# A change to a kernel

A Trainium2 kernel in raw Bass. Each change is traced through the code before it is run; then its result is given, and at the end why.

## The inputs

From the reference program:

~~~python
kernel_name = 'mk_xattn_ffn_d4_seqx_r8_cc85b9'
~~~

The reference program's inputs, by name, type and shape:

~~~text
x: float32 [32, 64, 128]
ctx_1024: float32 [32, 64, 128]
mask_Bx1xSxS2_ik0: int32 [32, 1, 64, 64]
L0_ffn_w1: float32 [512, 128]
L0_ffn_conv_w: float32 [512, 1, 3]
L0_ffn_conv_b: float32 [512]
L0_ffn_w2: float32 [128, 512]
L1_xattn_Wk: float32 [128, 128]
L1_xattn_Wq: float32 [128, 128]
L1_xattn_Wv: float32 [128, 128]
L1_xattn_Wu: float32 [128, 128]
L1_xattn_bu: float32 [128]
L1_ffn_Wg: float32 [128, 8]
L1_ffn_bg: float32 [8]
L1_ffn_W1: float32 [8, 128, 512]
L1_ffn_b1: float32 [8, 512]
L1_ffn_W2: float32 [8, 512, 128]
L1_ffn_b2: float32 [8, 128]
L2_xattn_Wq: float32 [16, 128, 8]
L2_xattn_Wk: float32 [16, 128, 8]
L2_xattn_Wv: float32 [16, 128, 8]
L2_xattn_Wo: float32 [128, 128]
L2_xattn_bo: float32 [128]
L2_ffn_phi: float32 [128, 64, 32]
L2_ffn_W: float32 [64, 128, 128]
L2_ffn_b: float32 [64, 128]
L3_xattn_Wq: float32 [128, 128]
L3_xattn_bq: float32 [128]
L3_xattn_Wk: float32 [128, 128]
L3_xattn_bk: float32 [128]
L3_xattn_Wv: float32 [128, 128]
L3_xattn_bv: float32 [128]
L3_xattn_Wo: float32 [128, 128]
L3_xattn_bo: float32 [128]
L3_ffn_proj_w: float32 [6, 128]
L3_ffn_anchors: float32 [6, 6]
L3_ffn_routing_temp: float32 []
L3_ffn_w1: float32 [6, 128, 64]
L3_ffn_w2: float32 [6, 64, 128]
~~~

## The kernel

This version passes the check below. Parts that the changes do not touch are left out, as marked.

~~~python
from contextlib import ExitStack
import concourse.bass as bass
from concourse import mybir
F32 = mybir.dt.float32
BF16 = mybir.dt.bfloat16
I32 = mybir.dt.int32
ALU = mybir.AluOpType
ACT = mybir.ActivationFunctionType
AX = mybir.AxisListType
B, S, D = 32, 64, 128
N = B * S
T = N // 128
G = 4
TILES = 39
# ... lines 15 to 38 left out
class Norm:
    def __init__(self, nc, core, st, name, banks, by_quarters=False):
        self.nc, self.core, self.banks, self.by_quarters = nc, core, banks, by_quarters
# ... lines 42 to 49 left out
    def variances(self, dve, g):
        dve.wait_ge(self.stats_done, 4 * g + 4)
        for t in range(4 * g, 4 * g + 4):
            last = self.nc.vector.bn_aggr(self.meanvar[:, t, :], self.stats[:, t, :])
        last.then_inc(self.var_done, 1)
    def normalise(self, dve, g):
        nc, x, xn, cols = self.nc, self.core.x, self.core.xn, slice(4 * g, 4 * g + 4)
        dve.wait_ge(self.std_done, g + 1)
        nc.vector.reciprocal(self.rstd[:, cols], self.std[:, cols]).then_inc(self.rstd_done, 1)
        dve.wait_ge(self.rstd_done, g + 1)
        nc.vector.scalar_tensor_tensor(self.shift[:, cols], self.meanvar[:, cols, 0], -1.0, self.rstd[:, cols],
                                       ALU.mult, ALU.mult).then_inc(self.shift_done, 1)
        for t in (4 * g, 4 * g + 1):
            nc.vector.tensor_scalar(xn[:, t, :], x[:, t, :], self.meanvar[:, t, 0:1], self.rstd[:, t:t + 1],
                                    ALU.subtract, ALU.mult).then_inc(self.xn_v, 1)
    def rows(self, g):
# ... lines 66 to 86 left out
    def turn(self, pe, g):
        for k in range(4):
            pe.wait_ge(self.xn_v if k < 2 else self.xn_a, 2 * g + k % 2 + 1)
            last = self.nc.tensor.transpose(self.banks[g][:, 128 * k:128 * k + 128], self.core.xn[:, 4 * g + k, :], self.core.ident[:])
        last.then_inc(self.turned_done, 1)
    def ready(self, pe, g):
        pe.wait_ge(self.xnT_a if g < G // 2 else self.xnT_v, g % 2 + 1)
class Queries:
    def __init__(self, nc, core, st, w, norm, banks, kT, own_values, values, ring):
        self.nc, self.core, self.w, self.norm, self.banks = nc, core, w, norm, banks
        self.kT, self.own_values, self.values, self.ring = kT, own_values, values, ring
        self.qT = core.xn[:].rearrange("p t d -> p (t d)")
        self.q_made, self.q_taken, self.zeroed = (st.sem(f"{w['name']}_{s}") for s in ("q_made", "q_taken", "zeroed"))
    def ask(self, pe, g):
        self.norm.ready(pe, g)
        self.nc.tensor.matmul(self.banks[g], self.w["Wq"][:], self.core.xnT[:, 512 * g:512 * g + 512], start=True, stop=True).then_inc(self.q_made, 1)
    def take_a(self, act, g):
        act.wait_ge(self.q_made, g + 1)
        self.nc.scalar.activation(self.qT[:, 512 * g:512 * g + 512], self.banks[g], ACT.Identity, bias=self.w["bq"][:, 0:1])
    def take_v(self, dve, g):
        dve.wait_ge(self.q_made, g + 1)
        self.nc.vector.tensor_scalar_add(self.qT[:, 512 * g:512 * g + 512], self.banks[g], self.w["bq"][:, 0:1])
    def lay_apart(self, pool):
        nc, T_, DK = self.nc, T, 8
        apart = self.values.rearrange("p (t m b g d) -> p t m b g d", t=T_, m=8, b=2, g=2)
        nc.gpsimd.memset(self.values, 0.0).then_inc(self.zeroed, 1)
        pool.wait_ge(self.zeroed, 1)
        for g in range(2):
            rows = slice(64 * g, 64 * g + 64)
            own = self.own_values[rows].rearrange("p (t b m d) -> p b t m d", b=2, m=8, d=DK)
            for b in range(2):
                nc.gpsimd.tensor_copy(apart[rows, :, :, b, g, :], own[:, b]).then_inc(self.zeroed, 1)
        pool.wait_ge(self.zeroed, 5)
    def clear(self, engine):
        engine.memset(self.values, 0.0).then_inc(self.zeroed, 1)
    def lay(self, g, copy):
        apart = self.values.rearrange("p (t m b g d) -> p t m b g d", t=T, m=8, b=2, g=2)
        rows = slice(64 * g, 64 * g + 64)
        own = self.own_values[rows].rearrange("p (t b m d) -> p b t m d", b=2, m=8, d=8)
        for b in range(2):
            copy(apart[rows, :, :, b, g, :], own[:, b]).then_inc(self.zeroed, 1)
    def spread(self, t):
        return spread_heads(self.nc, self.core, self.kT, self.ring[t % 4], t)
# ... lines 130 to 138 left out
        norm = Norm(nc, core, st, name, [st.ps(f"turned{i}", [128, 512])[:] for i in range(G)])
# ... lines 140 to 183 left out
def warp(nc, core):
# ... lines 185 to 187 left out
    with Step(nc, "warp") as st:
# ... lines 189 to 208 left out
        flat = lambda tile: tile.rearrange("p r s -> p (r s)")
        raw = root
        ahead, behind = slice(64, 96), slice(96, 128)
        spare = flat(dist2[:])
        after = spare[ahead, 0:W]
# ... lines 214 to 234 left out
        core.bit_meanvar = core.gates[:].rearrange("p t e -> p (t e)")[:, 0:2 * T].rearrange("p (t n) -> p t n", n=2)
# ... lines 236 to 242 left out
        sums_done, total_done, mean_done, per_mean_done = (st.sem("sums_done"), st.sem("total_done"), st.sem("mean_done"),
# ... lines 244 to 273 left out
        def _(pool):
# ... lines 275 to 296 left out
            nc.gpsimd.tensor_tensor(whole, table[ahead, R, 1:W], less, ALU.add).then_inc(whole_done, 1)
            nc.gpsimd.tensor_tensor(leaving, core.falling[ahead], slid, ALU.subtract).then_inc(meet_step, 1)
# ... lines 299 to 313 left out
        def _(act):
# ... lines 315 to 326 left out
            nc.scalar.activation(cq.rearrange("p q b k -> p b q k"), ctxT[:].rearrange("p (b q k) -> p b q k", q=4, k=16),
                                 ACT.Copy).then_inc(cq_done, 1)
# ... lines 329 to 331 left out
            for own, q, n in ((quarter(1), 3, 4), (quarter(1), 3, 0), (quarter(3), 2, None)):
                first, last = (0, 4 * S) if n == 4 else (4 * S, R * S) if n == 0 else (0, R * S)
                act.wait_ge(cost_in[q], 16)
                nc.scalar.activation(flat(mine[own])[:, first:last], flat(raw[own])[:, R * S - last:R * S - first][:, ::-1],
                                     ACT.Copy).then_inc(reversed_done, 1)
            act.wait_ge(core.loaded["l1"], core.l1["loads"])
            for g in range(G):
                act.wait_ge(part_done, 2 * g + 1)
                nc.scalar.activation(core.l1_asked[:, g, :, 1], by_head(dist_ps[0]), ACT.Copy).then_inc(v_read, 1)
# ... lines 341 to 344 left out
                nc.scalar.activation(by_head_keys[:, g], by_head(dist_ps[1]), ACT.Copy).then_inc(k_read, 1)
# ... lines 346 to 354 left out
            for g in range(G):
                act.wait_ge(keys_turned, g + 1)
                for i in range(2):
                    rows = slice(64 * i, 64 * i + 64)
# ... lines 359 to 363 left out
            nc.scalar.activation(core.biases[:, 2, :], last_bias, ACT.Copy).then_inc(bias_taken, 1)
# ... lines 365 to 374 left out
        def _(pe):
# ... lines 376 to 396 left out
            nc.tensor.matmul(total, core.ones[:], sums[:], start=True, stop=True).then_inc(total_done, 1)
# ... lines 398 to 411 left out
            def make_early(n, w):
                pe.wait_ge(core.loaded[w["name"]], w["loads"])
                of_parity = w["Wv"][:].rearrange("p (m g d) -> p g m d", g=2, d=8)
                for c in range(8):
                    if n or c >= 2:
                        pe.wait_ge(early_taken, 8 * n + c - 1)
                    bank = moved[2 + c % 2][:].rearrange("p k d -> p (k d)")
# ... lines 419 to 466 left out
        def _(dve):
# ... lines 468 to 488 left out
            dve.wait_ge(total_done, 1)
# ... lines 490 to 558 left out
            nc.vector.tensor_scalar(entries[ahead, 1, R - 1:R], meeting, -1.0, 2.0 * (S - 1), ALU.mult, ALU.add).then_inc(entered, 1)
# ... lines 560 to 596 left out
def bit_ffn(nc, core):
    H, C = 512, 4
    x, xn = core.x, core.xn
    with Step(nc, "bit") as st:
# ... lines 601 to 629 left out
        peak_done, step_done, per_done = st.sem("peak_done"), st.sem("step_done"), st.sem("per_done")
        raised_done, whole_done, scale_done = st.sem("raised_done"), st.sem("whole_done"), st.sem("scale_done")
        wholeT_done, wholeT_taken = st.sem("wholeT_done"), st.sem("wholeT_taken")
        down_done, added = st.sem("down_done"), st.sem("added")
        norm = Norm(nc, core, st, "ln2", [bank[:] for bank in up] + [turned[:].rearrange("p b s -> p (b s)")], True)
# ... lines 635 to 653 left out
        def _(pe):
# ... lines 655 to 681 left out
            def lower_tile(t):
                pe.wait_ge(wholeT_taken, t + 1)
                if t >= 2:
                    pe.wait_ge(added, t - 1)
# ... lines 686 to 718 left out
        def _(act):
            def normalise(g):
                act.wait_ge(shift_done, 2 if g else 1)
                for t in (4 * g + 2, 4 * g + 3):
                    last = nc.scalar.activation(xn[:, t, :], x[:, t, :], ACT.Identity, scale=rstd[:, t:t + 1], bias=shift[:, t:t + 1])
                last.then_inc(xn_a, 1)
            def take_in(g):
                act.wait_ge(turned_done, g + 1)
                mine = slice(8 * g, 8 * g + 8)
                nc.scalar.activation(inT[:, 1, mine, :], turned[:], ACT.Copy).then_inc(inT_done, 1)
                nc.scalar.activation(inT[:, 0, mine, 1:S], turned[:, :, 0:S - 1], ACT.Copy).then_inc(inT_done, 1)
                nc.scalar.activation(inT[:, 2, mine, 0:S - 1], turned[:, :, 1:S], ACT.Copy).then_inc(inT_done, 1)
# ... lines 731 to 735 left out
            def take_out(t):
# ... lines 737 to 739 left out
                nc.scalar.activation(wholeT[t % 2][:], wholeT_ps[t % 2][:], ACT.Copy).then_inc(wholeT_taken, 1)
# ... lines 741 to 771 left out
        def _(dve):
            def normalise(g):
                for t in (4 * g, 4 * g + 1):
                    last = nc.vector.tensor_scalar(xn[:, t, :], x[:, t, :], meanvar[:, t, 0:1], rstd[:, t:t + 1],
                                                   ALU.subtract, ALU.mult)
                last.then_inc(xn_v, 1)
# ... lines 778 to 795 left out
            def measure(t):
                dve.wait_ge(h_done, t + 1)
                own = slice(t, t + 1)
                nc.vector.tensor_reduce(peak[:, own], h[t % 3][:], AX.X, ALU.max, apply_absolute_value=True).then_inc(peak_done, 1)
                dve.wait_ge(peak_done, t + 1)
# ... lines 801 to 812 left out
            def add(t):
                dve.wait_ge(scale_done, t + 1)
                dve.wait_ge(down_done, t + 1)
                nc.vector.scalar_tensor_tensor(x[:, t, :], down[t % 2][:], scale[:, t:t + 1], x[:, t, :], ALU.mult,
                                               ALU.add).then_inc(added, 1)
# ... lines 818 to 840 left out
            for t in range(T + 3):
# ... lines 842 to 847 left out
                if t == T:
                    dve.wait_ge(added, 8)
# ... lines 850 to 853 left out
                if t == T + 1:
                    dve.wait_ge(added, 12)
# ... lines 856 to 863 left out
            dve.wait_ge(added, T)
# ... lines 865 to 874 left out
def attend(nc, core, name, score, value, output, mix_scale, spread, keys, prepared, next_norm, sets=1, loads=(), read=None,
# ... lines 876 to 879 left out
    with Step(nc, name) as st:
# ... lines 881 to 889 left out
        mix = st.ps("mix", [128, 512])
# ... lines 891 to 893 left out
        total_done, inv_done, share_done = st.sem("total_done"), st.sem("inv_done"), st.sem("share_done")
# ... lines 895 to 897 left out
        out_done, added = st.sem("out_done"), st.sem("added")
        both = [bank[:].rearrange("p n s -> p (n s)") for bank in scores]
        norm = Norm(nc, core, st, next_norm, [both[g // 2][:, 512 * (g % 2):512 * (g % 2) + 512] for g in range(G)])
# ... lines 901 to 907 left out
        def _(pool):
            def spread_keys(t):
# ... lines 910 to 915 left out
                spread(keys[t % 4], t).then_inc(keys_done, 1)
# ... lines 917 to 932 left out
        def _(pe):
# ... lines 934 to 940 left out
            def turn(t, j, done, free):
                pe.wait_ge(share_done, t + 1)
                if t:
                    pe.wait_ge(free, t)
                for k in range(4):
                    m = 4 * j + k
                    last = nc.tensor.transpose(turned[j][:, k, :], prob[t % 4][:, 2 * m:2 * m + 2, :], core.ident[:])
                last.then_inc(done, 1)
# ... lines 949 to 958 left out
            def put_out(t):
                pe.wait_ge(mixedT_done, t + 1)
                if t:
                    pe.wait_ge(added, t)
# ... lines 963 to 983 left out
            for g in range(G):
                if g == 3:
                    if not read:
                        pe.wait_ge(added, T)
                        keep_busy(nc, core, spare, 12)
                    norm.turn(pe, 3)
                if read:
                    norm.ready(pe, g)
                    read(pe, g, mix).then_inc(read_done, 1)
        @block.scalar
        def _(act):
# ... lines 995 to 1010 left out
            def take_turned(t, j, ready, done):
# ... lines 1012 to 1014 left out
                nc.scalar.activation(probT[t % 2][:, 4 * j:4 * j + 4, :], turned[j][:], ACT.Copy).then_inc(done, 1)
# ... lines 1016 to 1043 left out
        def _(dve):
# ... lines 1045 to 1053 left out
            def sum_up(t):
                dve.wait_ge(prob_done, t + 1)
                nc.vector.tensor_reduce(total[t % 2][:], prob[t % 4][:], AX.X, ALU.add).then_inc(total_done, 1)
            def invert(t):
                dve.wait_ge(total_done, t + 1)
# ... lines 1059 to 1061 left out
            def add(t):
                dve.wait_ge(out_done, t + 1)
                nc.vector.tensor_tensor(core.x[:, t, :], out[:, 0:128], core.x[:, t, :], ALU.add).then_inc(added, 1)
            for i in R:
# ... lines 1066 to 1079 left out
                if i == T + 1:
                    dve.wait_ge(added, 12)
# ... lines 1082 to 1089 left out
                if i == T + 3:
                    norm.normalise(dve, 1)
                    norm.normalise(dve, 2)
                    dve.wait_ge(added, 15)
                    for t in range(12, 15):
                        norm.statistics(t)
            dve.wait_ge(added, T)
# ... lines 1097 to 1149 left out
def choose_two(nc, st, dve, act_half, done, logits, first, weights, E):
# ... lines 1151 to 1159 left out
    for i, src in enumerate((logits, rest)):
# ... lines 1161 to 1164 left out
        nc.vector.tensor_tensor(equal[:], equal[:], first, ALU.mult).then_inc(step, 1)
# ... lines 1166 to 1191 left out
    core.moe_w1, core.moe_w2 = room("w1", [128, E, F]), room("w2", [128, E, C * D])
    core.sums = room("sums", [128, 2, 128], BF16)
    core.count, core.block_no, core.lane, core.spare_row = room("count", [128, 128]), room("block_no", [128, 2 * T]), room("lane", [128, 1]), room("spare_row", [128, TILES])
    core.moe_in = life.enter_context(nc.semaphore("moe_in"))
# ... lines 1196 to 1198 left out
def moe(nc, core):
    E, F, C, M = 8, 512, 4, 2 * T
    a, x, xn, xnT = core.a, core.x, core.xn, core.xnT
# ... lines 1202 to 1204 left out
    with Step(nc, "expert") as st:
# ... lines 1206 to 1216 left out
        rows = tables[:, 128 * M:128 * M + 2 * TILES * M].rearrange("p (m v j) -> p m v j", m=M, v=2)
# ... lines 1218 to 1245 left out
        flat = lambda bank: bank[:].rearrange("p c s -> p (c s)")
        norm = Norm(nc, core, st, "ln4", [up[0][:], up[1][:], flat(turned[0]), flat(turned[1])])
        values, ring = core.l1_keys[:].rearrange("p g j h k q -> p (g j h k q)"), core.l1_values[:].rearrange("p b q i k -> p (b q i k)")
        core.l2_values, core.l2_ring = values, [ring[:, 1024 * n:1024 * n + 1024] for n in range(4)]
        core.l2_queries = queries = Queries(nc, core, st, core.l2, norm, [bank[:] for bank in moved + down], core.early[:, 0:N],
                                            core.early[:, N:2 * N], values, core.l2_ring)
# ... lines 1252 to 1263 left out
        def _(sp):
            for g in range(G):
                sp.dma_start(rows_dram.rearrange("(t p) d -> p t d", p=128)[:, 4 * g:4 * g + 4, :], xn[:, 4 * g:4 * g + 4, :]).then_inc(stored, 16)
# ... lines 1267 to 1271 left out
        def _(pool):
# ... lines 1273 to 1288 left out
            queries.spread(0).then_inc(first_keys, 1)
# ... lines 1290 to 1292 left out
            pool.wait_ge(queries.zeroed, 1)
            queries.lay(1, nc.gpsimd.tensor_copy)
            pool.wait_ge(queries.zeroed, 5)
        @block.tensor
        def _(pe):
            def turn_taken(i):
# ... lines 1299 to 1340 left out
            experts = []
# ... lines 1342 to 1387 left out
        def _(act):
# ... lines 1389 to 1400 left out
            def take_hidden(i):
# ... lines 1402 to 1404 left out
                nc.scalar.activation(hiddenT[i % 2], turned[i % 2][:], ACT.Copy).then_inc(hiddenT_done, 1)
            def prepare_side(n):
# ... lines 1407 to 1409 left out
                nc.scalar.activation(side(k, t), core.ident[:], ACT.Copy, scale=share[:, 3 - k, t:t + 1]).then_inc(side_done, 1)
# ... lines 1411 to 1418 left out
            act.wait_ge(queries.zeroed, 1)
# ... lines 1420 to 1434 left out
        def _(dve):
# ... lines 1436 to 1441 left out
            first = core.first8[:].unsqueeze(1).broadcast_to([128, T, E])
# ... lines 1443 to 1494 left out
            experts = {}
# ... lines 1496 to 1512 left out
            def give(i):
# ... lines 1514 to 1516 left out
                nc.vector.tensor_tensor(given[i % RING], down[i % 2][:, 0:D],
                                        b2[:, bass.ds(experts[i], 1), :].rearrange("p e d -> p (e d)"), ALU.add).then_inc(given_done, 1)
# ... lines 1519 to 1552 left out
def head_attention(nc, core, name, w, masked, queries, next_norm, **read):
    qT, values = queries.qT, queries.values.rearrange("p (t m w) -> p t m w", t=T, m=8)
    def score(out, keys, t):
        keys = keys.rearrange("p (a b s) -> p a b s", a=8, b=2)
        for r in range(2):
            rows = slice(64 * r, 64 * r + 64)
# ... lines 1559 to 1577 left out
def l3_attention(nc, core):
    E = 6
# ... lines 1580 to 1588 left out
    head_attention(nc, core, "l3", core.l3, False, core.l3_queries, "ln7", read=code_group, on_act=take_codes)
def soft_moe(nc, core):
    a = core.a
    I, SC, P4 = 8, 256, 4
    with Step(nc, "soft") as st:
# ... lines 1594 to 1596 left out
        spread = [core.l3_ring[:].rearrange("p (t s) -> p t s", t=T), st.sb("spread1", [128, T, SC])]
# ... lines 1598 to 1606 left out
        slots = [st.sb(f"slots{n}", [128, 2, 2, SC]) for n in range(3)]
        outs = [st.sb(f"outs{n}", [128, 2, 2, 2, D]) for n in range(3)]
        acc = st.sb("acc", [128, T, D])
        own = st.sb("own", [128, I, T])
        neg = st.sb("neg", [128, I, T])
        gap = st.sb("gap", [128, I, T])
        scale = st.sb("scale", [128, I, T])
        sums = st.sb("sums", [128, I, T])
        token = st.sb("token", [128, 3, T])
        slot_ps = [st.ps(f"slot_ps{h}", [128, 2, SC]) for h in range(2)]
        turn_ps = [st.ps(f"turn_ps{n}", [128, 2, 2, 128]) for n in range(2)]
        expert_ps = [st.ps(f"expert_ps{c}", [128, 2, 2, D]) for c in range(2)]
        mix_ps = st.ps("mix_ps", [128, 4, D])
        swap_ps = st.ps("swap_ps", [128, 2, SC])
        W_in = [st.sem(f"W_in{p}") for p in range(2)]
        logit_done, logit_taken = st.sem("logit_done"), st.sem("logit_taken")
        high_step, tall_done, tall_swapped, peak_done = (st.sem("high_step"), st.sem("tall_done"), st.sem("tall_swapped"),
                                                         st.sem("peak_done"))
# ... lines 1625 to 1627 left out
        total_done, inv_done, share_done = st.sem("total_done"), st.sem("inv_done"), st.sem("share_done")
        turn_done, turn_taken = st.sem("turn_done"), st.sem("turn_taken")
        slot_done, slot_taken = st.sem("slot_done"), st.sem("slot_taken")
        expert_done, expert_taken = st.sem("expert_done"), st.sem("expert_taken")
        mix_done, added = st.sem("mix_done"), st.sem("added")
        token_step, put_done = st.sem("token_step"), st.sem("put_done")
        flat = lambda bank: bank[:].rearrange("p a b -> p (a b)")
# ... lines 1635 to 1645 stand in the diff
                if i >= 2:
                    sp.wait_ge(expert_done, 16 * (i - 1))
                    sp.wait_ge(expert_taken, 16 * (i - 1))
# ... lines 1649 to 1652 left out
        def _(pe):
            def logits(j, k):
# ... lines 1655 to 1658 left out
                elif j >= 2:
                    pe.wait_ge(slot_taken, 8 * (j - 1))
                elif j == 1:
                    pe.wait_ge(logit_taken, 8)
                for tt in range(2):
                    t = 2 * k + tt
                    last = nc.tensor.matmul(slot_ps[k % 2][:, tt, :], core.xnT[:, 128 * t:128 * t + 128],
                                            phi[:, 2 * j:2 * j + 2, :], start=True, stop=True)
                last.then_inc(logit_done, 1)
            def swap_tall(j):
# ... lines 1669 to 1684 stand in the diff
                                                   core.ident[:])
                last.then_inc(turn_done, 1)
# ... lines 1687 to 1694 stand in the diff
                        pe.wait_ge(high_step, 7 * i + 14)
                for tt in range(2):
# ... lines 1697 to 1703 stand in the diff
                u = 8 * i + g
                if g == 0 and c == 0:
                    pe.wait_ge(W_in[i % 2], 64 * (i // 2 + 1))
                pe.wait_ge(slot_taken, u + 1)
                if u:
                    pe.wait_ge(expert_taken, 2 * u - 1 + c)
                for h in range(2):
                    for tt in range(2):
                        for j in range(4):
                            last = nc.tensor.matmul(expert_ps[c][32 * j:32 * j + 32, h, tt, :],
                                                    slots[u % 3][:, h, tt, 128 * c + 32 * j:128 * c + 32 * j + 32],
                                                    W[i % 2][:, 4 * c + j, :], start=True, stop=True, tile_position=(0, 32 * j))
                last.then_inc(expert_done, 1)
            def mix(i, g):
# ... lines 1718 to 1729 stand in the diff
            pe.wait_ge(core.loaded["phi"], 16)
            pe.wait_ge(core.loaded["halves"], 16)
            for k in range(8):
# ... lines 1733 to 1738 left out
            turn(0, 0)
            turn(0, 1)
            swap_part(0)
            for k in range(2, 7):
                turn(0, k)
# ... lines 1744 to 1751 stand in the diff
                    logits(i + 1, 0)
                    logits(i + 1, 1)
                if i:
                    mix(i - 1, 7)
                    for k in range(7):
# ... lines 1757 to 1783 stand in the diff
        @block.scalar
        def _(act):
            def take_logits(j, k):
# ... lines 1787 to 1789 left out
                nc.scalar.activation(spread[j % 2][:, 2 * k:2 * k + 2, :], slot_ps[k % 2][:], ACT.Copy).then_inc(logit_taken, 1)
            def take_turned(i, k):
                act.wait_ge(turn_done, 8 * i + k + 1)
                nc.scalar.activation(combT[:, :, 2 * k:2 * k + 2, :], turn_ps[k % 2][:], ACT.Copy).then_inc(turn_taken, 1)
            def take_slots(i, g):
                u = 8 * i + g
                act.wait_ge(slot_done, u + 1)
# ... lines 1797 to 1803 stand in the diff
                    act.wait_ge(own_done, 2 * k + 2)
                elif k == 0:
                    act.wait_ge(neg_done, j + 1)
                    act.wait_ge(turn_done, 8 * j)
                for t in range(4 * k, 4 * k + 4):
                    last = nc.scalar.activation(comb[:, t, :], spread[j % 2][:, t, :], ACT.Exp, bias=(neg if j else own)[:, j, t:t + 1],
                                                accum_out=sums[:, j, t:t + 1])
                last.then_inc(comb_done, 1)
            def exp_gap(j):
                act.wait_ge(gap_done, j)
                nc.scalar.activation(scale[:, j, :], gap[:, j, :], ACT.Exp).then_inc(scale_done, 1)
            def exp_spread(j, k):
                act.wait_ge(low_done, 4 * j + k + 1)
                nc.scalar.activation(spread[j % 2][:, quarter(k), :], spread[j % 2][:, quarter(k), :], ACT.Exp).then_inc(exp_done, 1)
            for k in range(8):
                take_logits(0, k)
            exp_comb(0, 0)
            exp_comb(0, 1)
            take_logits(1, 0)
            take_logits(1, 1)
            exp_comb(0, 2)
            exp_spread(0, 0)
            exp_comb(0, 3)
            exp_spread(0, 1)
            take_logits(1, 2)
            take_logits(1, 3)
            exp_spread(0, 2)
            exp_spread(0, 3)
            for k in range(4, 8):
                take_logits(1, k)
            for i in range(I):
                ahead = i + 1 < I
                if i and ahead:
                    take_logits(i + 1, 0)
                    take_logits(i + 1, 1)
                for k in range(7):
# ... lines 1840 to 1858 stand in the diff
                        norm.shift_rows(act, 0)
            norm.deviate(act, 1)
            norm.shift_rows(act, 1)
# ... lines 1862 to 1867 left out
            queries.take_a(act, 0)
            queries.take_a(act, 2)
        @block.gpsimd
        def _(pool):
            def lower(j, k):
                pool.wait_ge(peak_done, j + 1)
                pool.wait_ge(comb_done, 4 * j + k + 1)
                nc.gpsimd.tensor_tensor(spread[j % 2][:, quarter(k), :], spread[j % 2][:, quarter(k), :], wide(peak),
                                        ALU.subtract).then_inc(low_done, 1)
            def share(j, k):
                pool.wait_ge(inv_done, j + 1)
                nc.gpsimd.tensor_tensor(spread[j % 2][:, quarter(k), :], spread[j % 2][:, quarter(k), :], wide(inv),
                                        ALU.mult).then_inc(share_done, 1)
            clear_released(nc, pool)
            for j in range(I):
# ... lines 1883 to 1894 left out
            pool.wait_ge(turn_done, 8 * I)
            queries.lay_apart(pool)
            for t in range(4):
                queries.spread(t)
        @block.vector
        def _(dve):
            def heighten(j, k, own):
                if k == 1:
                    if j:
                        dve.wait_ge(tall_done, j)
                    nc.vector.tensor_tensor(high[:], spread[j % 2][:, 0:2, :], own, ALU.max).then_inc(high_step, 1)
# ... lines 1906 to 1928 left out
            def take_peak(j):
                dve.wait_ge(tall_swapped, j + 1)
                if j:
                    dve.wait_ge(low_done, 4 * j)
                nc.vector.tensor_tensor(peak[:], tall[:], swap_ps[:, 0, :], ALU.max).then_inc(peak_done, 1)
            def lower_first(k):
                dve.wait_ge(peak_done, 1)
                dve.wait_ge(comb_done, k + 1)
                nc.vector.tensor_tensor(spread[0][:, quarter(k), :], spread[0][:, quarter(k), :], wide(peak),
                                        ALU.subtract).then_inc(low_done, 1)
            def share_first():
                dve.wait_ge(inv_done, 1)
                nc.vector.tensor_tensor(spread[0][:, quarter(0), :], spread[0][:, quarter(0), :], wide(inv),
                                        ALU.mult).then_inc(share_done, 1)
            def add_up(j, k):
                dve.wait_ge(exp_done, 4 * j + k + 1)
                for m in range(2):
                    here = spread[j % 2][:, 4 * k + 2 * m:4 * k + 2 * m + 2, :]
                    if k == 0 and m == 0:
                        if j:
                            dve.wait_ge(part_done, j)
                        dve_first.append(here)
                    elif k == 0:
                        nc.vector.tensor_tensor(low[:], dve_first[-1], here, ALU.add).then_inc(sum_step, 1)
                    else:
                        dve.wait_ge(sum_step, 7 * j + 2 * k + m - 1)
                        nc.vector.tensor_tensor(low[:], low[:], here, ALU.add).then_inc(sum_step, 1)
                if k == 3:
                    dve.wait_ge(sum_step, 7 * j + 7)
                    if j:
                        dve.wait_ge(part_swapped, j)
                    nc.vector.tensor_tensor(part[:], low[:, 0, :], low[:, 1, :], ALU.add).then_inc(part_done, 1)
            def invert(j):
                dve.wait_ge(part_swapped, j + 1)
                nc.vector.tensor_tensor(total[:], part[:], swap_ps[:, 1, :], ALU.add).then_inc(total_done, 1)
                dve.wait_ge(total_done, j + 1)
# ... lines 1965 to 1967 left out
            def take_experts(i, g, c):
                u = 8 * i + g
                dve.wait_ge(expert_done, 2 * u + c + 1)
                if u >= 3:
                    dve.wait_ge(mix_done, u - 2)
                nc.vector.tensor_tensor(outs[u % 3][:, c].rearrange("p h t d -> p (h t) d"),
                                        expert_ps[c][:].rearrange("p h t d -> p (h t) d"),
                                        bias[i % 2][:, c, :].unsqueeze(1).broadcast_to([128, 4, D]),
                                        ALU.add).then_inc(expert_taken, 1)
            def add(i, g):
# ... lines 1978 to 1984 stand in the diff
                        dve.wait_ge(added, u)
# ... lines 1986 to 1992 stand in the diff
                dve.wait_ge(scale_done, I - 1)
                nc.vector.tensor_copy(token[:, 0, :], sums[:, 0, :]).then_inc(token_step, 1)
                for j in range(1, I):
# ... lines 1996 to 1999 left out
                dve.wait_ge(token_step, 2 * I - 1)
                nc.vector.reciprocal(token[:, 2, :], token[:, 0, :]).then_inc(token_step, 1)
            def put(g):
                dve.wait_ge(token_step, 2 * I)
                dve.wait_ge(added, 8 * (I - 1) + g + 1)
                for t in (2 * g, 2 * g + 1):
                    nc.vector.scalar_tensor_tensor(core.x[:, t, :], acc[:, t, :], token[:, 2, t:t + 1], core.x[:, t, :],
                                                   ALU.mult, ALU.add).then_inc(put_done, 1)
            def survey_rows(tiles):
                for t in tiles:
                    dve.wait_ge(put_done, t + 1)
                    norm.statistics(t)
# ... lines 2012 to 2015 left out
            take_peak(0)
# ... lines 2017 to 2020 left out
            add_up(0, 0)
            survey(1, 1)
            lower_first(3)
            add_up(0, 1)
            survey(1, 2)
            add_up(0, 2)
            survey(1, 3)
            add_up(0, 3)
            invert(0)
            share_first()
            survey(1, 4)
            survey(1, 5)
# ... lines 2033 to 2040 stand in the diff
                    survey(i + 1, 0)
                    survey(i + 1, 1)
                if i:
                    add(i - 1, 7)
                if i and ahead:
                    for k in range(2, 8):
                        survey(i + 1, k)
# ... lines 2048 to 2082 stand in the diff
            put(6)
            put(7)
            norm.normalise(dve, 2)
            survey_rows(range(12, T))
            norm.variances(dve, 3)
            norm.take_v(dve, 2)
            norm.normalise(dve, 3)
            norm.take_v(dve, 3)
            queries.take_v(dve, 1)
            queries.take_v(dve, 3)
def code_moe(nc, core):
    E, HID, K, P, AHEAD = 6, 64, 6, 3, 12
    x, xnT = core.x, core.xnT
    there = lambda t: 0 <= t < T
    with Step(nc, "codex") as st:
        code, dot, logits = core.code, st.sb("dot", [128, T, E]), st.sb("logits", [128, T, E])
        both = st.sb("both", [128, T, E, K])
# ... lines 2100 to 2109 left out
        down_done, added, stored = st.sem("down_done"), st.sem("added"), st.sem("stored")
# ... lines 2111 to 2113 left out
        def _(sp):
            for g in range(G):
                sp.wait_ge(added, g + 1)
# ... lines 2117 to 2120 left out
        def _(pe):
# ... lines 2122 to 2132 left out
            def lower_tile(t):
                g, k = divmod(t, 4)
                pe.wait_ge(hiddenT_done, t + 1)
                if g >= 2 and k == 0:
                    pe.wait_ge(added, g - 1)
# ... lines 2138 to 2148 left out
        def _(dve):
# ... lines 2150 to 2161 left out
            first = core.first6[:].unsqueeze(1).broadcast_to([128, T, E])
# ... lines 2163 to 2168 left out
            def add(g):
                dve.wait_ge(down_done, 4 * g + 4)
                nc.vector.tensor_tensor(x[:, 4 * g:4 * g + 4, :], down[g % 2][:], x[:, 4 * g:4 * g + 4, :], ALU.add).then_inc(added, 1)
# ... lines 2172 to 2177 left out
        def _(act):
# ... lines 2179 to 2181 left out
            def take(t):
# ... lines 2183 to 2185 left out
                nc.scalar.activation(hiddenT[t % 2][:], turned[t % 2][:, 0:P, :], ACT.Copy).then_inc(hiddenT_done, 1)
# ... lines 2187 to 2198 left out
    core.columns, core.lines, core.falling = (ways[:, S * n:S * n + S] for n in range(3))
    core.batch_of = ways[:, 3 * S:3 * S + 4 * T].rearrange("p (d h t) -> p d h t", d=2, h=2)
    core.tilt = ways[:, 3 * S + 4 * T:]
    load("ways", ways[:], a["ways"])
    core.bit_mean = sb("bit_mean", [128, 2])
    core.tap_w = sb("tap_w", [128, 3, 512])
    core.bit_w2 = sb("bit_w2", [128, 512], BF16)
    core.bias_parts = sb("bias_parts", [65, 512], BF16)
    core.ones16 = sb("ones16", [65, 128], BF16)
    core.bias16 = sb("bias16", [65, 3, D], BF16)
    core.Wg, core.bg = sb("Wg", [128, 8]), sb("bg", [128, 8])
    core.first8, core.gates = sb("first8", [128, 8]), sb("gates", [128, T, 8])
# ... lines 2211 to 2232 left out
    core.head_of = sb("head_of", [128, 8])
    load("head_of", core.head_of[:], a["head_of"])
    core.mask = sb("mask", [128, T, S], I32)
    core.mask_bias = sb("mask_bias", [128, T * S], BF16)
# ... lines 2237 to 2241 left out
    core.parity, core.tile_of = sb("parity", [128, 2]), sb("tile_of", [128, 4])
    load("l1", core.parity[:], a["parity"])
    load("l1", core.tile_of[:], a["tile_of"])
    core.l1_xq = core.xnT[:].rearrange("p (q b k) -> p q b k", q=4, k=16)
    core.code_loads = 16 * 6
    core.code_w, core.code_temp = sb("code_w", [128, 6]), sb("code_temp", [128, 1])
    core.code_w1, core.code_w2 = sb("code_w1", [128, 384]), sb("code_w2", [128, 3, D])
    core.anchors, core.first6 = sb("anchors", [128, 6, 6]), sb("first6", [128, 6])
    core.code_route, core.code = sb("code_route", [128, T, 6]), sb("code", [128, T, 6])
# ... lines 2251 to 2254 left out
    core.halves = sb("halves", [128, 128])
    core.phi = sb("phi", [128, 16, 128])
    load("halves", core.halves[:], a["halves"])
    load("phi", core.phi[:], a["soft_phi"].rearrange("c d s -> d c s"))
def layout(v):
# ... lines 2260 to 2268 left out
    rows = np.asarray(v["ctx_1024"])
# ... lines 2270 to 2332 left out
    core = Core()
# ... lines 2334 to 2336 left out
        core.x = sb("x_tok", [128, T, D])
        core.xflat = core.x[:].rearrange("p t d -> p (t d)")
        core.xn = sb("xn_tok", [128, T, D])
        core.xnT = sb("xnT", [128, N])
        core.ctxT = sb("ctxT", [128, N])
        core.gathered = [life.enter_context(nc.semaphore(f"gathered{r}")) for r in range(8)]
        core.scattered = [life.enter_context(nc.semaphore(f"scattered{r}")) for r in range(8)]
        core.a = a
        core.loaded = {}
# ... lines 2346 to 2352 left out
        core.ident, core.ones, core.eps, core.zero = consts[:, 0:128], consts[:, 128:256], consts[:, 256:257], consts[:, 257:258]
        core.ident16 = consts[:, 258:322].bitcast(BF16)
# ... lines 2355 to 2358 left out
        core.consts_count = 16
        load("ctxT", core.ctxT[:], a["ctxT"])
        prepare(nc, core, sb, load)
        core.kept_life, core.l1_life = ExitStack(), ExitStack()
        core.l1_asked = core.kept_life.enter_context(nc.sbuf_tensor("l1_asked", [128, G, 8, 2, 16, 4], F32))
        core.kept_in = life.enter_context(nc.semaphore("kept_in"))
        core.kept_dram = nc.dram_tensor("kept", [128, 2 * N], F32, kind="Internal").ap()
        core.early = core.l1_life.enter_context(nc.sbuf_tensor("early", [128, 2 * N], F32))
        core.l1_keys = core.l1_life.enter_context(nc.sbuf_tensor("l1_keys", [128, G, 2, 8, 16, 4], F32))
        core.l1_values = core.l1_life.enter_context(nc.sbuf_tensor("l1_values", [128, B, 4, 2, 16], F32))
        named = lambda *names: [entry for entry in loads if entry[2] in [core.loaded[n] for n in names]]
        core.first_loads, core.beside = named("x0", "x1", "x2", "x3", "consts", "ctxT", "ways"), named("l1", "l2", "l3")
        core.late = [entry for entry in loads if entry not in core.first_loads + core.beside]
# ... lines 2372 to 2389 left out
        Step.ended.extend(core.loaded[n].num for n in ("ctx", "bit", "taps", "bias", "biases"))
# ... lines 2391 to 2417 left out
~~~

## The check

Each version is built for the chip and then run in the instruction-level simulator with its race detector on. The run must end, and the outputs must be finite and agree with the reference within bounds. A version can fail by a data race, a semaphore race, a deadlock, NaN or inf, wrong values, a read of memory that it has not written, or a refusal by the build. The simulator fills memory that was never written with NaN and refuses most reads of bytes that still belong to an earlier tile.

## Change 1, to the kernel above

~~~diff
--- before.py
+++ after.py
@@ -1635,11 +1635,13 @@
         flat4 = lambda bank: bank[:].rearrange("p a b s -> p (a b s)")
         norm = Norm(nc, core, st, "ln6", [flat4(turn_ps[0]), flat4(turn_ps[1]), flat(slot_ps[0]), flat(slot_ps[1])])
         kept = core.l1_asked[:].rearrange("p g h j k q -> p (g h j k q)")
-        core.l3_queries = queries = Queries(nc, core, st, core.l3, norm, [flat(swap_ps), flat4(expert_ps[0]), flat4(expert_ps[1]), flat(mix_ps)],
+        core.l3_queries = queries = Queries(nc, core, st, core.l3, norm, [flat(mix_ps), flat4(expert_ps[0]), flat4(expert_ps[1]), flat(swap_ps)],
                                             kept[:, 0:N], kept[:, N:2 * N], core.l3_values[:], [core.l3_ring[:, 1024 * n:1024 * n + 1024] for n in range(4)])
         block = st.block()
         quarter = lambda k: slice(4 * k, 4 * k + 4)
         wide = lambda v: v[:].unsqueeze(1).broadcast_to([128, 4, SC])
+        mixed = [mix_ps[:], swap_ps[:, 0, :].rearrange("p (t d) -> p t d", d=D)]
+        filled = [[bank[:] for bank in slot_ps], [bank[:].rearrange("p c t s -> p c (t s)") for bank in turn_ps]]
         @block.sync
         def _(sp):
             for i in range(I):
@@ -1669,16 +1671,21 @@
                 pe.wait_ge(tall_done, j + 1)
                 if j:
                     pe.wait_ge(peak_done, j)
+                if j >= 2:
+                    pe.wait_ge(added, 8 * j - 8)
                 nc.tensor.matmul(swap_ps[:, 0, :], core.halves[:], tall[:], start=True, stop=True).then_inc(tall_swapped, 1)
             def swap_part(j):
                 pe.wait_ge(part_done, j + 1)
                 if j:
                     pe.wait_ge(total_done, j)
+                    pe.wait_ge(added, 8 * j - 2)
                 nc.tensor.matmul(swap_ps[:, 1, :], core.halves[:], part[:], start=True, stop=True).then_inc(part_swapped, 1)
             def turn(i, k):
                 pe.wait_ge(comb_done, 4 * i + k // 2 + 1)
                 if 8 * i + k >= 2:
                     pe.wait_ge(turn_taken, 8 * i + k - 1)
+                if i and k < 2:
+                    pe.wait_ge(slot_taken, 8 * i)
                 for c in range(2):
                     for tt in range(2):
                         last = nc.tensor.transpose(turn_ps[k % 2][:, c, tt, :], comb[:, 2 * k + tt, 128 * c:128 * c + 128],
@@ -1687,8 +1694,10 @@
             def fill_slots(i, g):
                 u = 8 * i + g
                 pe.wait_ge(share_done, 4 * i + g // 2 + 1)
-                if g:
-                    pe.wait_ge(slot_taken, u)
+                if g >= 2:
+                    pe.wait_ge(slot_taken, u - 1)
+                elif g:
+                    pe.wait_ge(turn_taken, 8 * i + 8)
                 else:
                     pe.wait_ge(logit_taken, min(8 * i + 16, 8 * I))
                     if 1 <= i < I - 1:
@@ -1697,7 +1706,7 @@
                     t = 2 * g + tt
                     for h in range(2):
                         rows = slice(64 * h, 64 * h + 64)
-                        last = nc.tensor.matmul(slot_ps[h][:, tt, :], core.xn[rows, t, :], spread[i % 2][rows, t, :],
+                        last = nc.tensor.matmul(filled[g % 2][h][:, tt, :], core.xn[rows, t, :], spread[i % 2][rows, t, :],
                                                 start=True, stop=True)
                 last.then_inc(slot_done, 1)
             def experts(i, g, c):
@@ -1718,12 +1727,16 @@
                 u = 8 * i + g
                 pe.wait_ge(expert_taken, 2 * u + 2)
                 pe.wait_ge(turn_taken, 8 * i + g + 1)
-                if u:
-                    pe.wait_ge(added, u)
+                if u >= 2:
+                    pe.wait_ge(added, u - 1)
+                if g == 1:
+                    pe.wait_ge(peak_done, min(i + 2, I))
+                if g == 7 and i + 1 < I:
+                    pe.wait_ge(total_done, i + 2)
                 for tt in range(2):
                     for c in range(2):
                         for j in range(4):
-                            last = nc.tensor.matmul(mix_ps[32 * j:32 * j + 32, tt, :],
+                            last = nc.tensor.matmul(mixed[g % 2][32 * j:32 * j + 32, tt, :],
                                                     combT[:, c, 2 * g + tt, 32 * j:32 * j + 32], outs[u % 3][:, c, j // 2, tt, :],
                                                     start=(c == 0), stop=(c == 1), tile_position=(0, 32 * j))
                 last.then_inc(mix_done, 1)
@@ -1744,8 +1757,6 @@
             for i in range(I):
                 ahead = i + 1 < I
                 if i:
-                    experts(i - 1, 7, 0)
-                    experts(i - 1, 7, 1)
                     mix(i - 1, 6)
                     swap_part(i)
                 if i and ahead:
@@ -1757,27 +1768,30 @@
                         if ahead and k + 2 < 8:
                             logits(i + 1, k + 2)
                         turn(i, k)
-                fill_slots(i, 0)
-                turn(i, 7)
-                for g in range(1, 8):
-                    if g == (1 if i else 2) and ahead:
+                for g in range(0, 8, 2):
+                    fill_slots(i, g)
+                    if g == 0:
+                        turn(i, 7)
+                    if g == (0 if i else 2) and ahead:
                         swap_tall(i + 1)
-                    fill_slots(i, g)
-                    experts(i, g - 1, 0)
-                    experts(i, g - 1, 1)
-                    if g >= 2:
+                    fill_slots(i, g + 1)
+                    if g:
                         mix(i, g - 2)
-            experts(I - 1, 7, 0)
-            experts(I - 1, 7, 1)
+                        mix(i, g - 1)
+                    for u in (g, g + 1):
+                        experts(i, u, 0)
+                        experts(i, u, 1)
             mix(I - 1, 6)
             norm.turn(pe, 0)
             mix(I - 1, 7)
             norm.turn(pe, 1)
+            pe.wait_ge(added, 8 * I - 1)
             queries.ask(pe, 0)
             norm.turn(pe, 2)
             pe.wait_ge(expert_taken, 16 * I)
             queries.ask(pe, 1)
             norm.turn(pe, 3)
+            pe.wait_ge(added, 8 * I)
             queries.ask(pe, 2)
             pe.wait_ge(added, 8 * I)
             queries.ask(pe, 3)
@@ -1797,7 +1811,7 @@
                 if u >= 3:
                     act.wait_ge(expert_done, 2 * u - 4)
                 for h in range(2):
-                    last = nc.scalar.activation(slots[u % 3][:, h], slot_ps[h][:], ACT.Copy)
+                    last = nc.scalar.activation(slots[u % 3][:, h], filled[g % 2][h], ACT.Copy)
                 last.then_inc(slot_taken, 1)
             def exp_comb(j, k):
                 if j == 0:
@@ -1840,19 +1854,22 @@
                     if i and ahead and k + 2 < 8:
                         take_logits(i + 1, k + 2)
                     take_turned(i, k)
-                for g in range(8):
+                for g in range(0, 8, 2):
                     take_slots(i, g)
                     if g == 0:
                         take_turned(i, 7)
+                    take_slots(i, g + 1)
                     if ahead:
-                        h = g if i else g - 1
-                        if 0 <= h < 4:
-                            exp_comb(i + 1, h)
-                        if h == 0:
-                            exp_gap(i + 1)
-                        if 2 <= h < 6:
-                            exp_spread(i + 1, h - 2)
-                    elif g == 5:
+                        if g < 4:
+                            exp_comb(i + 1, g)
+                            if g == 0:
+                                exp_gap(i + 1)
+                            exp_comb(i + 1, g + 1)
+                        first = g - 2 if i else g - 4
+                        if first in (0, 2):
+                            exp_spread(i + 1, first)
+                            exp_spread(i + 1, first + 1)
+                    elif g == 4:
                         norm.begin()
                         norm.deviate(act, 0)
                     elif g == 6:
@@ -1978,7 +1995,7 @@
                 u = 8 * i + g
                 dve.wait_ge(mix_done, u + 1)
                 if i == 0:
-                    nc.vector.tensor_copy(acc[:, 2 * g:2 * g + 2, :], mix_ps[:, 0:2, :]).then_inc(added, 1)
+                    nc.vector.tensor_copy(acc[:, 2 * g:2 * g + 2, :], mixed[g % 2][:, 0:2, :]).then_inc(added, 1)
                 else:
                     if g == 0:
                         dve.wait_ge(scale_done, i)
@@ -1986,7 +2003,7 @@
                     for tt in range(2):
                         t = 2 * g + tt
                         last = nc.vector.scalar_tensor_tensor(acc[:, t, :], acc[:, t, :], scale[:, i, t:t + 1],
-                                                              mix_ps[:, tt, :], ALU.mult, ALU.add)
+                                                              mixed[g % 2][:, tt, :], ALU.mult, ALU.add)
                     last.then_inc(added, 1)
             def invert_tokens():
                 dve.wait_ge(comb_done, 4 * I)
@@ -2033,8 +2050,6 @@
             for i in range(I):
                 ahead = i + 1 < I
                 if i:
-                    take_experts(i - 1, 7, 0)
-                    take_experts(i - 1, 7, 1)
                     add(i - 1, 6)
                     invert(i)
                 if i and ahead:
@@ -2048,35 +2063,48 @@
                     conclude(i + 1)
                 if not ahead:
                     invert_tokens()
-                for g in range(1, 8):
-                    take_experts(i, g - 1, 0)
-                    if g == (1 if i else 2) and ahead:
+                for g in range(0, 8, 2):
+                    if g == 2 and i == 0:
+                        take_peak(1)
+                    if g:
+                        add(i, g - 2)
+                        add(i, g - 1)
+                    if not ahead and g == 6:
+                        norm.normalise(dve, 0)
+                    take_experts(i, g, 0)
+                    if g == 0 and i and ahead:
                         take_peak(i + 1)
-                    if i == 0 and g == 1:
+                    if i == 0 and g == 0:
                         survey(1, 6)
                         survey(1, 7)
-                    take_experts(i, g - 1, 1)
-                    if i == 0 and g == 1:
+                    take_experts(i, g, 1)
+                    if i == 0 and g == 0:
                         conclude(1)
-                    if g >= 2:
-                        add(i, g - 2)
-                    if not ahead and g >= 3:
-                        put(g - 3)
-                    if not ahead and g in (4, 6):
-                        survey_rows(range(2 * g - 8, 2 * g - 4))
-                        norm.variances(dve, g // 2 - 2)
-                    if not ahead and g in (5, 7):
-                        norm.normalise(dve, g // 2 - 2)
-                    h = g if i else g - 1
-                    if ahead and h >= 4:
-                        add_up(i + 1, h - 4)
+                    if ahead and g == 6:
+                        add_up(i + 1, 3 if i else 0)
+                    take_experts(i, g + 1, 0)
+                    take_experts(i, g + 1, 1)
+                    if ahead and i and g == 2:
+                        add_up(i + 1, 0)
+                    if ahead and i and g == 4:
+                        add_up(i + 1, 1)
+                        add_up(i + 1, 2)
+                    if not ahead and 2 <= g < 6:
+                        put(g - 2)
+                        put(g - 1)
+                    if not ahead and g == 4:
+                        survey_rows(range(4))
+                        norm.variances(dve, 0)
                 if i == 0:
-                    add_up(1, 3)
-            take_experts(I - 1, 7, 0)
-            take_experts(I - 1, 7, 1)
+                    for k in range(1, 4):
+                        add_up(1, k)
+            put(4)
+            survey_rows(range(4, 8))
+            norm.variances(dve, 1)
             survey_rows(range(8, 10))
             add(I - 1, 6)
             put(5)
+            norm.normalise(dve, 1)
             survey_rows(range(10, 12))
             norm.variances(dve, 2)
             add(I - 1, 7)
~~~

### Trace

1. Hunks in order.
- Queries banks: `mix_ps` and `swap_ps` trade places. `mixed` is added (even g `mix_ps`, odd g `swap_ps[:, 0, :]`), and `filled` (even g `slot_ps`, odd g `turn_ps`).
- `swap_tall`, `swap_part`, `turn`: new waits on `added` and `slot_taken`.
- `fill_slots`: bank by parity; waits `slot_taken` u-1 or `turn_taken` 8i+8.
- `mix`: bank by parity; waits `added` u-1, `peak_done`, `total_done`.
- PE loop: groups go in pairs, and `experts(i,7)` moves into iteration i. The tail gains `added` waits.
- ACT: `take_slots` uses `filled`; pair order; `exp_comb`, `exp_gap`, `exp_spread`, `deviate` move.
- DVE: `add` reads `mixed`; pair order; `take_peak`, `add_up`, `put`, surveys and `normalise` move.

2. Shapes. `turn_ps` [128,2,2,128] regrouped is [128,2,256], one 2 KiB bank, so `[:, tt, :]` has SC=256 columns. `slots[u % 3][:, h]` is also [128,2,256]. `swap_ps[:, 0, :]` has 256 columns and becomes [128,2,128]. `add` at i=0 takes `[:, 0:2, :]`, which fits both banks. PE writes and ACT/DVE read PSUM, which is legal.

3. `filled` hazards.
- Fill(i,0) uses `slot_ps`. For i=7 no logits intervene, and the last reader is `take_slots(6,6)`. PE has already passed `experts(6,7)`, whose `pe.wait_ge(slot_taken, u + 1)` is 56. Closed.
- Fill(i,1) overwrites both `turn_ps` banks. Readers up to turn 7 are covered by `turn_taken` 8i+8. ACT runs slots 0, turned 7, slots 1, so no cycle arises.
- Fill(i,2) waits 8i+1 and fill(i,3) waits 8i+2, each naming the previous reader of its own bank pair; fill(i,7) waits 8i+6, through slot 5.
- Turn(i,0) and turn(i,1) reuse `turn_ps` after fill(i-1,7): `slot_taken` 8i covers it.
- Logits(i+1,·) write `slot_ps` behind `slot_taken` 8i for i+1>=2. Closed.

4. `slots` and `expert_ps` rings. `take_slots` u waits `expert_done` 2u-4, meaning both halves of u-3. For slot 3 that is 2, experts 0, issued in PE pair 0. Experts(u,0) waits `expert_taken` 2u-1, which is take (u-1,0). The DVE order of takes is still (u,0),(u,1), so both counts hold.

5. `outs` ring. Take u waits `mix_done` u-2, so mix u-3 is done. In pair g=2, take 3 needs mix 0. PE issues fill 2, fill 3, mix 0, mix 1, then experts 2 and 3; DVE adds 0 and 1 first. At take 8i+1 the need is mix (i-1,6), issued at the top of i. No cycle.

6. `mixed` reuse. Mix u waits `added` u-1, which is add u-2, the same parity. Mix(i,0) needs add(i-1,6), done before `invert(i)`. Mix(i-1,7) needs 8i-2, add(i-1,5), done in DVE pair 6. Mix(i,2) is 8i+1, add(i,0), at DVE pair 2. Closed.

7. Does `swap_ps` collide now that two purposes share its bank? The Trainium skill's PSUM page makes the hazard bank by quadrant, even at disjoint columns.
- `swap_part(i)` against a DVE read of mix(i-1,5): `added` 8i-2 covers that add.
- Mix(i-1,7) against `invert(i)` reading column half 1: the wait is `total_done` (i-1)+2 = i+1. Covered.
- `swap_tall(i+1)`, i>=1, against add(i-1,7): `added` 8(i+1)-8 = 8i. Covered. For j=1 no odd mix precedes it, since PE issues it before mix(0,1).
- Mix(i,1) against `take_peak(i+1)`: `peak_done` i+2. Covered; at i=7 it is capped at 8.
- Accumulation: each c pair for a tt and quadrant closes before the next `start` in that quadrant, because c=1 follows c=0 inside one tt and tt=1 follows both. Clearing bits leaves finished data alone, as the same page says.

8. Deadlock at i=0. DVE pair 0: take(0,0,0), survey 6 and 7, take(0,0,1), `conclude(1)`, takes of 1. PE supplies experts 0 after fill 1, which needs ACT's turned 7. ACT then stops in `exp_comb(1,0)` on `neg_done` 2. The body of `conclude` is left out; it was placed before this activation's release in the old order too, now after both takes of group 0, which need only slots 0, already taken. PE pair 2 issues `swap_tall(1)` after `tall_done` 2; DVE `take_peak(1)` opens its pair 2, before add 0. Mix(0,1) needs `peak_done` 2. ACT pair 4 does `exp_spread(1,0)`, after combs 0 to 3 and the peak. DVE `add_up(1,0)` at pair 6 and the rest after the loop follow `exp_spread(1,3)` at ACT pair 6. No cycle appears.

9. Middle trip i=3. PE top: mix(2,6), `swap_part(3)` on `part_done` 4, from `add_up(3,3)` at DVE pair 6 of i=2. ACT had made `exp_spread(3,3)` in pair 4. DVE: add(2,6), `invert(3)`, surveys 0 and 1, add(2,7); PE mix(2,7) needs `total_done` 4, given by that invert. `swap_tall(4)` needs `added` 24 and `tall_done` 5, both before DVE's group loop. Take(3,0,0) precedes `take_peak(4)`, and PE reaches experts(3,0) without needing that peak. Pair 2: ACT's `exp_spread(4,0)` needs Pool's `lower`, hence peak 5 and comb; both are available. The Pool loop order is left out, but it is unchanged.

10. `combT` and `comb`. `take_turned` waits only `turn_done`; mix(i-1,7) still precedes every turn(i,k) on PE, and the tensor page says matmuls complete in program order. `exp_comb(i+1,0)` waits `turn_done` 8(i+1), so comb is free.

11. Last trip, i=7. DVE pair 2: adds 0,1, takes 2,3, puts 0,1. Pair 4: adds 2,3, takes, puts 2,3, survey 0..3, variances 0. ACT waits for it in `deviate(act, 0)` at pair 4, after slots 4 and 5, enough for experts 4 and 5. DVE pair 6: adds 4,5 need mixes after fill 7, which needs `slot_taken` 62, already given. Then `normalise(dve, 0)` needs `std_done` 1.
Does it overwrite `xn` too soon? It writes tiles 0,1; fill(7,0) read them, and DVE has already waited `expert_done` for group 5, later on PE. ACT's tiles 2,3 follow `take_slots(7,7)`. Closed.

12. Tail. `put(4)` gives `put_done` 10 after eight from puts 0..3, so surveys 4..7 and 8,9 run. `variances(dve, 1)` frees ACT's `deviate(act, 1)`, so `normalise(dve, 1)` finds `std_done` 2. `put(5)` gives 12 for surveys 10,11. PE: mix 6, turn 0, mix 7 (`added` 62, pair 6), turn 1, then `added` 63 before ask 0 on `mix_ps`. Expert banks wait `expert_taken` 128; ask 3 on `swap_ps` waits `added` 64. Norm banks `turn_ps` and `slot_ps` were last read by `take_slots`, and `experts(7,7)` waited 64. DVE add 7 and variances 2 wait on nothing later. ACT lines 1862 to 1867 are left out but unchanged.

13. Weights: `W_in` is waited at g=0, and SP's reload waits on `expert_done` and `expert_taken` 16(i-1), which come earlier now. `added` at add(i,0) still waits u=8i before rereading `acc`.

14. Weighing: no fault was found. The riskiest access is the odd mix in `swap_ps` beside DVE's reads of the same bank; `peak_done`, `total_done` and the two `added` waits close it. The remaining risk sits in the left-out bodies of `conclude` and the Pool loop. The forecast is a pass.

Verdict before the run: it passes the check (chance of passing: 87 in 100).

### Result

The version passed the check. It also gave the right result on a Trainium2 chip.

## Why change 1 passed

A near version failed with a data race:

~~~text
PsumBankConflict: PSUM bank conflict (core 0): DVE READ(soft_mix_ps) and the earlier PE WRITE(soft_mix_ps) both use PSUM bank 6, partitions 0-31, and nothing orders them: the earlier instruction is PE instruction #2332 and engine DVE is only synchronized with PE instructions through #2319.
Prior Instruction I-8876 :  PE Matmult out=[dt.float32@soft_mix_ps_set+384:[[512, 32], [1, 128]]] in=[dt.float32@soft_outs1_set+640:[[1024, 128], [1, 128]], dt.float32@soft_combT_set+2432:[[4096, 128], [1, 32]]] start_tensor_calc=False stop_tensor_calc=True tile_size=(128, 32) tile_position=(0, 0) 
[cut]
~~~

From that version to this one (the hunks that bear on the fault; 4 others are left out):

~~~diff
--- before.py
+++ after.py
@@ -1636,9 +1636,10 @@
         norm = Norm(nc, core, st, "ln6", [flat4(turn_ps[0]), flat4(turn_ps[1]), flat(slot_ps[0]), flat(slot_ps[1])])
         kept = core.l1_asked[:].rearrange("p g h j k q -> p (g h j k q)")
-        core.l3_queries = queries = Queries(nc, core, st, core.l3, norm, [flat(swap_ps), flat4(expert_ps[0]), flat4(expert_ps[1]), flat(mix_ps)],
+        core.l3_queries = queries = Queries(nc, core, st, core.l3, norm, [flat(mix_ps), flat4(expert_ps[0]), flat4(expert_ps[1]), flat(swap_ps)],
                                             kept[:, 0:N], kept[:, N:2 * N], core.l3_values[:], [core.l3_ring[:, 1024 * n:1024 * n + 1024] for n in range(4)])
         block = st.block()
         quarter = lambda k: slice(4 * k, 4 * k + 4)
         wide = lambda v: v[:].unsqueeze(1).broadcast_to([128, 4, SC])
+        mixed = [mix_ps[:], swap_ps[:, 0, :].rearrange("p (t d) -> p t d", d=D)]
         filled = [[bank[:] for bank in slot_ps], [bank[:].rearrange("p c t s -> p c (t s)") for bank in turn_ps]]
         @block.sync
@@ -1671,4 +1672,6 @@
                 if j:
                     pe.wait_ge(peak_done, j)
+                if j >= 2:
+                    pe.wait_ge(added, 8 * j - 8)
                 nc.tensor.matmul(swap_ps[:, 0, :], core.halves[:], tall[:], start=True, stop=True).then_inc(tall_swapped, 1)
             def swap_part(j):
@@ -1676,4 +1679,5 @@
                 if j:
                     pe.wait_ge(total_done, j)
+                    pe.wait_ge(added, 8 * j - 2)
                 nc.tensor.matmul(swap_ps[:, 1, :], core.halves[:], part[:], start=True, stop=True).then_inc(part_swapped, 1)
             def turn(i, k):
@@ -1726,8 +1730,12 @@
                 if u >= 2:
                     pe.wait_ge(added, u - 1)
+                if g == 1:
+                    pe.wait_ge(peak_done, min(i + 2, I))
+                if g == 7 and i + 1 < I:
+                    pe.wait_ge(total_done, i + 2)
                 for tt in range(2):
                     for c in range(2):
                         for j in range(4):
-                            last = nc.tensor.matmul(mix_ps[32 * j:32 * j + 32, 2 * (g % 2) + tt, :],
+                            last = nc.tensor.matmul(mixed[g % 2][32 * j:32 * j + 32, tt, :],
                                                     combT[:, c, 2 * g + tt, 32 * j:32 * j + 32], outs[u % 3][:, c, j // 2, tt, :],
                                                     start=(c == 0), stop=(c == 1), tile_position=(0, 32 * j))
@@ -1986,5 +1996,5 @@
                 dve.wait_ge(mix_done, u + 1)
                 if i == 0:
-                    nc.vector.tensor_copy(acc[:, 2 * g:2 * g + 2, :], mix_ps[:, 2 * (g % 2):2 * (g % 2) + 2, :]).then_inc(added, 1)
+                    nc.vector.tensor_copy(acc[:, 2 * g:2 * g + 2, :], mixed[g % 2][:, 0:2, :]).then_inc(added, 1)
                 else:
                     if g == 0:
@@ -1994,5 +2004,5 @@
                         t = 2 * g + tt
                         last = nc.vector.scalar_tensor_tensor(acc[:, t, :], acc[:, t, :], scale[:, i, t:t + 1],
-                                                              mix_ps[:, 2 * (g % 2) + tt, :], ALU.mult, ALU.add)
+                                                              mixed[g % 2][:, tt, :], ALU.mult, ALU.add)
                     last.then_inc(added, 1)
             def invert_tokens():
~~~

The riskiest point is that PE issues a pair of mixes ahead of DVE's adds. `pe.wait_ge(added, u - 1)` lets mix u write while `add` of u-1 still reads. In the near version both parities shared `mix_ps`, at columns `2 * (g % 2) + tt`. The message's PE write starts at column 384, with `soft_combT_set+2432` (2048+384), which is group 1, tt 1, c 1. DVE's read is likely `add(i, 0)`, which had waited only for the first mix. Disjoint columns do not help: the message and the Trainium skill's PSUM page both count bank and partition quadrant.

`mixed = [mix_ps[:], swap_ps[:, 0, :]...]` puts odd groups in another bank, so `added` u-1 covers the last read of the same parity.

That bank also serves the swaps. `swap_part(i)` waits `added` 8i-2 and `swap_tall(i+1)` waits 8i. Mix (i,1) waits `peak_done` i+2, and mix (i,7) waits `total_done` i+2. For i=0 `take_peak(1)` precedes `add(0, 0)`, and `swap_tall(1)` precedes every mix. At the end `added` 63 guards `ask(0)` on `mix_ps`, and 64 guards `ask(3)` on `swap_ps`.

The trace in hindsight. The forecast was right. Steps 6 and 7 decided it: step 6 recounts `added` u-1 as the add of the same parity, and step 7 closes every swap and mix pair by bank. Recounted, one detail is false: step 8 says that `add_up(1, 0)` follows `exp_spread(1, 3)`, but of `exp_done` it waits only for 5, which `exp_spread(1, 0)` gives at ACT pair 4; only `add_up(1, 3)` waits for `exp_spread(1, 3)`. The slip does not touch the verdict. Step 8 leans on the left-out body of `conclude`, step 9 on the left-out Pool loop, and step 12 on left-out ACT lines. The pass settles those doubts for the simulator, and the right result on the chip agrees.

To carry over. When PSUM output is double-buffered so that PE may run one group ahead of a reader, check that the two buffers lie in different banks. If the second bank has another user, check a wait in each direction between the two uses.
